# A change to a kernel

A Trainium2 kernel in raw Bass for eight cores. Each change is traced through the code before it is run; then its result is given, and at the end why.

## The inputs

From the reference program:

~~~python
kernel_name = 'mk_seq_postln_d1_jaxref_1024_db65d4'
def setup_inputs(seed: int = 0):
    np.random.seed(seed)
    _w = jnp.asarray
    def _L0_attn_setup():
        import jax, jax.numpy as jnp
        import numpy as np
        key = jax.random.key(seed)
        kx, kf = jax.random.split(key)
        x = jax.random.normal(kx, (4, 8192, 1024), dtype=jnp.float32)
        filt = jax.random.normal(kf, (2048,), dtype=jnp.float32)
        return {'x': x, 'filt': filt}
    _L0_attn_in = _L0_attn_setup()
    def _L0_ffn_setup():
        import jax, jax.numpy as jnp
        import numpy as np
        D_IN, D_HID = (1024, 4096)
        def _ternary(key, shape):
            return jax.random.randint(key, shape, -1, 2).astype(jnp.float32)
        def _tlin(x, w, s):
            return jnp.einsum('bsi,oi->bso', x, w) * s
        key = jax.random.key(seed)
        ks = jax.random.split(key, 12)
        inv = lambda fan: 1.0 / np.sqrt(fan).astype(np.float32)
        return {'x': jax.random.normal(ks[0], (4, 2048, D_IN), dtype=jnp.float32), 'w1_w': _ternary(ks[1], (D_HID, D_IN)), 'w1_s': jax.random.uniform(ks[2], (D_HID,), dtype=jnp.float32) * inv(D_IN), 'w2_w': _ternary(ks[3], (D_HID, D_IN)), 'w2_s': jax.random.uniform(ks[4], (D_HID,), dtype=jnp.float32) * inv(D_IN), 'h1_w': _ternary(ks[5], (D_HID, D_HID)), 'h1_s': jax.random.uniform(ks[6], (D_HID,), dtype=jnp.float32) * inv(D_HID), 'h2_w': _ternary(ks[7], (D_HID, D_HID)), 'h2_s': jax.random.uniform(ks[8], (D_HID,), dtype=jnp.float32) * inv(D_HID), 'w3_w': _ternary(ks[9], (D_IN, D_HID)), 'w3_s': jax.random.uniform(ks[10], (D_IN,), dtype=jnp.float32) * inv(D_HID)}
    _L0_ffn_in = _L0_ffn_setup()
    _d = {
        "L0_attn_x": _L0_attn_in["x"],
        "L0_attn_filt": _L0_attn_in["filt"],
        "L0_ffn_w1_w": _L0_ffn_in["w1_w"],
        "L0_ffn_w1_s": _L0_ffn_in["w1_s"],
        "L0_ffn_w2_w": _L0_ffn_in["w2_w"],
        "L0_ffn_w2_s": _L0_ffn_in["w2_s"],
        "L0_ffn_h1_w": _L0_ffn_in["h1_w"],
        "L0_ffn_h1_s": _L0_ffn_in["h1_s"],
        "L0_ffn_h2_w": _L0_ffn_in["h2_w"],
        "L0_ffn_h2_s": _L0_ffn_in["h2_s"],
        "L0_ffn_w3_w": _L0_ffn_in["w3_w"],
        "L0_ffn_w3_s": _L0_ffn_in["w3_s"],
    }
    _x0 = _d["L0_attn_x"]
    _d["L0_attn_x"] = jax.random.normal(jax.random.fold_in(jax.random.key(seed), 1), (4, 4096, 1024), dtype=_x0.dtype)
    del _x0
    return _d
~~~

## The kernel

This version passes the check below. Parts that the changes do not touch are left out, as marked.

~~~python
import numpy as np
import contextlib
import concourse.bass as bass
import concourse.mybir as mybir
from concourse.bass_utils import run_bass_kernel_spmd
F32 = mybir.dt.float32
BF16 = mybir.dt.bfloat16
AF = mybir.ActivationFunctionType
ALU = mybir.AluOpType
TOK = 2048
D = 1024
HID = 4096
L = 2048
NT = TOK // 128
NCH = 32
NP = 2
TP = TOK // NP
TH = TP // 2
NTP = TP // 128
NOG = HID // 128
NIC = D // 128
NB = 16
NSLOT = 3
GSLOT = 6
HST = NB * 4
KPASS = NOG + 2 * HST
G11, G12, G21, G22 = 0, 1, 2, 3
TS = 9
GP1, GP5, GP6, GP2, GP7, GP4, GP3 = ((2 * i + 1, 2 * i + 2) for i in range(7))
NGG = 14
U11, U12, U22 = 1, 2, 9
V11, V12, V22 = 0, 2, 3
XT = (10, 8)
S4, S3, S1, S7 = 4, 5, 6, 7
S6 = (8, 10)
NARR = 11
W3CELL = ((1, 0), (9, 0), (4, 0), (5, 0), (6, 0), (9, 1), (9, 2), (9, 3),
          (7, 0), (1, 1), (4, 1), (5, 1), (6, 1), (7, 1), (1, 2), (4, 2))
YCELL = ((7, 3), (4, 3), (5, 2), (6, 2), (7, 2), (5, 3), (6, 3), (1, 3))
NM = 8
NG = 4
NSTG = 6
NSL = 11
NF = 18
NXF = 3
WARM = 20
SLOT_P = {("Z", 3): 0, ("Z", 2): 1, ("Z", 1): 2, ("Z", 0): 9, ("P", 3): 3, ("P", 2): 4,
          ("P", 1): 5, ("P", 0): 6, ("Q", 2): 7, ("Q", 1): 10, ("Q", 0): 8}
SLOT_AB = {("A", 7): 3, ("B", 6): 7, ("A", 6): 1, ("B", 5): 2, ("A", 5): 9, ("B", 4): 10,
           ("A", 4): 8, ("B", 3): 4, ("A", 3): 5, ("B", 2): 6, ("A", 2): 0, ("B", 1): 7,
           ("A", 1): 3, ("B", 0): 2, ("A", 0): 1, ("B", 7): 0}
SLOT = {**SLOT_P, **SLOT_AB, ("Q", 3): 0}
def chunk_of(n, h):
    return 2 * (2 * NM - 1 - n) + h
def build_nc():
    nc = bass.Bass("TRN2", target_bir_lowering=False)
    x_h = nc.dram_tensor("x", [NCH * 128, D], F32, kind="ExternalInput").ap()
    F_h = nc.dram_tensor("Ft", [128, NF, 128], F32, kind="ExternalInput").ap()
    w12_h = nc.dram_tensor("w12", [NOG, 128, 2048], F32, kind="ExternalInput").ap()
    h1_h = nc.dram_tensor("h1", [HST, 128, 2048], F32, kind="ExternalInput").ap()
    h2_h = nc.dram_tensor("h2", [HST, 128, 2048], F32, kind="ExternalInput").ap()
    w3_h = nc.dram_tensor("w3", [16, 128, 2048], F32, kind="ExternalInput").ap()
    scl_h = nc.dram_tensor("scl", [128, 4 * NOG], F32, kind="ExternalInput").ap()
    s3b_h = nc.dram_tensor("s3b", [128, D], F32, kind="ExternalInput").ap()
    out_h = nc.dram_tensor("out", [TOK, D], F32, kind="ExternalOutput").ap()
    x1b_h = nc.dram_tensor("x1b", [TOK, D], BF16, kind="Internal").ap()
    x1f_h = nc.dram_tensor("x1f", [TOK, D], F32, kind="Internal").ap()
    es = contextlib.ExitStack()
    sem = lambda name: es.enter_context(nc.semaphore(name))
# ... lines 70 to 81 left out
    s_x1T = [sem(f"s_x1T{i}") for i in range(4)]
    s_res = [sem(f"s_res{i}") for i in range(NTP)]
    s_out = [sem(f"s_out{i}") for i in range(NTP)]
    s_eps = sem("s_eps")
    s_fp = sem("s_fp")
# ... lines 87 to 103 left out
    s_comb = sem("s_comb")
    s_y = sem("s_y")
    s_yn = sem("s_yn")
    s_hi = sem("s_hi")
# ... lines 108 to 123 left out
    s_step = sem("s_step")
    s_pw3 = sem("s_pw3")
    sb = lambda name, shape, dt: es.enter_context(nc.sbuf_tensor(name, shape, dt))
    eps = sb("eps", [128, 1], F32)
    warm = sb("warm", [128, 1], F32)
    bsw = sb("bsw", [128, NTP, 12], F32)
    scl = sb("scl_sb", [128, 4 * NOG], F32)
    bst = [sb(f"bst{i}", [128, 12], F32) for i in range(2)]
    mv = [sb(f"mv{i}", [128, 4], F32) for i in range(2)]
    mvc = [sb(f"mvc{i}", [128, 6], F32) for i in range(4)]
    pp = [es.enter_context(nc.psum_tensor(f"pp{i}", [128, 1024], F32)) for i in range(4)]
    es_conv = contextlib.ExitStack()
    cb = lambda name, shape, dt: es_conv.enter_context(nc.sbuf_tensor(name, shape, dt))
# ... lines 137 to 139 left out
    Fall = es_f.enter_context(nc.sbuf_tensor("Fst", [128, NF, 128], F32))
# ... lines 141 to 151 left out
    Wf = es_f.enter_context(nc.sbuf_tensor("Wf", [128, 2, 6, 128], F32))
# ... lines 153 to 163 left out
    ws = es_ws.enter_context(nc.sbuf_tensor("ws", [128, 2, 2560], BF16))
    es_ws.close()
    es_gs = contextlib.ExitStack()
    gsb = es_gs.enter_context(nc.sbuf_tensor("gsb", [128, 2, 1024], BF16))
    gsa = es_gs.enter_context(nc.sbuf_tensor("gsa", [128, 3, 1024], BF16))
    es_gs.close()
    s3b = sb("s3b_sb", [128, D], F32)
    sb("ws_rest", [128, 1536], F32)
    es_v = contextlib.ExitStack()
    Rf = es_v.enter_context(nc.sbuf_tensor("Rf", [128, NARR, 4, D], F32))
    es_v.close()
    R = sb("R", [128, NARR, NB, TH], BF16)
# ... lines 176 to 181 left out
    def slot_of(k):
        j = k % KPASS
        if j >= NOG:
            return (j - NOG) % NSLOT
        r = j // 2
        return 2 * (r if r < 2 else (0, 2, 1)[(r - 2) % 3]) + j % 2
    def loaded(k):
        return 16 * len([u for u in range(k + 1) if slot_of(u) == slot_of(k)])
    def before(k):
        last = [u for u in range(k) if slot_of(u) == slot_of(k)]
        return last[-1] if last else None
# ... lines 193 to 206 left out
    zero = xe[9][:, 0, 0, 0:512]
    def bank(n):
        return pp[n % 8 // 2][:, (n % 2) * 512:(n % 2 + 1) * 512]
    def load_o1(m):
        return NM - 1 - m
    def load_o(m):
        return NM + 2 * (NM - 1 - m)
    def load_e(m):
        return load_o(m) + 1
    def lands(i):
        return 16 * len([u for u in range(2, i + 1) if u % NSTG == i % NSTG])
    def raw(i):
        return stg[i % NSTG]
    def home(kind, i):
        if kind in "ZP":
            return raw(load_o1(2 * i + 1))
        if kind == "Q":
            return raw(load_o1(2 * i + 2))
        return raw(load_o(i) if kind == "A" else load_e(i + 1))
    def parts(kind, i):
        e = xe[SLOT[kind, i]]
        return e[:, 0, :, :], e[:, 1, :, :]
    def y1_home(n):
        return x1f[n // 2 % NXF] if n % 2 == 0 else Pb[NM - 1 - n // 2]
    def filt(r, k):
        return 16 if k == 4 else k // 2 * 8 + (0, 2, 1, 3)[r] * 2 + k % 2
    def last_step(p, q):
        return (p + 1) * 2 * HST - 3 + q
    def tensor_program(t):
        def product(pair, fh, fl, e, c, first, stop, chained=False, halves=range(2)):
            h, l = e[0][:, c, :], e[1][:, c, :]
            for g in halves:
                o = slice(g * 512, (g + 1) * 512)
                t.matmul(pair[:, o], fh, h[:, o], start=first, stop=False, skip_group_check=chained)
                t.matmul(pair[:, o], fh, l[:, o], start=False, stop=False, skip_group_check=chained)
                mm = t.matmul(pair[:, o], fl, h[:, o], start=False, stop=stop, skip_group_check=chained)
            return mm
        def wtap(pair, f, kh, e, c, first, stop, chained=False, halves=range(2)):
            last = 17 if f >= 4 else 16
            fh, fl = (Fh[:, last, :], Fl[:, last, :]) if kh == 2 else (Wh[:, kh, f, :], Wl[:, kh, f, :])
            return product(pair, fh, fl, e, c, first, stop, chained, halves)
        def w_tile(pair, kind, n, taps, chained=False, only=(0, 1, 2)):
            live = [(kh, c) for kh in range(min(taps, NG - n) - 1, -1, -1) for c in range(2) if kh < 2 or c == 0]
            for i, (kh, c) in enumerate(live):
                if kh not in only:
                    continue
                if kh == 0 and c == 0:
                    t.wait_ge(s_lo, split_no[kind, n])
                f = {"Z": 4 + c, "Q": 2 * c + 1, "P": 2 * c}[kind]
                mm = wtap(pair, f, kh, parts(kind, n + kh), c, i == 0 and not chained, i == len(live) - 1, chained)
            return mm
        def ab_tile(m, kind):
            q = 2 * (NM - 1 - m) + (kind == "A")
            if q < 2:
                t.wait_ge(s_pev, 4)
                t.wait_ge(s_podd, 2)
            elif q < 4:
                t.wait_ge(s_pev, 5)
                t.wait_ge(s_podd, 3)
# ... lines 266 to 269 left out
            for i, (k, c) in enumerate(live):
                if k == 0 and c == 0:
                    t.wait_ge(s_lo, split_no[kind, m])
                f = filt(r + c, k)
                mm = product(pp[q % 4], Fh[:, f, :], Fl[:, f, :], parts(kind, m + k), c, i == 0, i == len(live) - 1)
            mm.then_inc(s_ab, 1)
        t.wait_ge(s_zero, 1)
        for i in range(WARM):
# ... lines 278 to 290 left out
        for g in range(2):
            t.wait_ge(s_lo, split_no["Z", 3, 1, g])
            mm = wtap(pp[1], 2, 0, z3, 1, False, True, halves=[g])
        mm.then_inc(s_zb, 1)
        t.wait_ge(s_fp, 4)
        wtap(pp[0], 5, 0, z3, 1, False, False)
# ... lines 297 to 301 left out
        for c in range(2):
            t.wait_ge(s_lo, split_no["P", 3, c])
            mm = wtap(pp[0], 2 * c, 0, parts("P", 3), c, False, c == 1)
        mm.then_inc(s_zp, 1)
        for i in range(4):
            t.matmul(pp[2][:, 0:512], zero[:, 0:128], zero, start=False, stop=False, skip_group_check=True)
        for n in (2, 1, 0):
            a, b = pp[n % 2 * 2 ^ 2], pp[(n % 2 * 2 ^ 2) + 1]
            if n == 1:
                t.wait_ge(s_pev, 2)
                t.wait_ge(s_fneg, 1)
            elif n == 0:
                t.wait_ge(s_pev, 3)
            only = (0,) if n == 2 else (0, 1, 2)
# ... lines 316 to 325 left out
        for p in range(NP):
            for i in range(4):
                t.wait_ge(s_x1T[i], 16 * (p + 1))
            for r in range(NB):
# ... lines 330 to 333 left out
                X, Y, W = ([bank(6 * r + i + w) for w in range(2)] for i in (0, 4, 2))
                def x1T(ic, rows):
                    return R[:, XT[p], 2 * ic + rows, :]
                def tsum(i):
                    return lambda ic: R[:, TS, 4 * i + ic, :]
                def bank_free(i):
                    if p == 0:
                        t.wait_ge(s_take, 13 + i // 2)
                    else:
                        t.wait_ge(s_y, p * 16 - 8 + i + 1)
                def half(bk, a, w, rhs, first=True):
                    for ic in range(4):
                        o = w * 512 + ic * 128
                        mm = t.matmul(bk[w], a[:, o:o + 128], rhs(ic), start=first and ic == 0,
                                      stop=ic == 3, skip_group_check=not first)
                    mm.then_inc(s_gp, 1)
                b11, b21, b22 = lambda ic: x1T(ic, 0), lambda ic: x1T(4 + ic, 0), lambda ic: x1T(4 + ic, 1)
                t.wait_ge(s_wq[slot_of(k)], loaded(k))
                if r < 2:
# ... lines 353 to 379 left out
                for w in range(2):
                    t.wait_ge(s_gt, 6 * n + 3 + w)
                    half(X, wa[:, 1024:2048], w, tsum(2), False)
                for w in range(2):
                    t.wait_ge(s_gt, 6 * n + 5 + w)
                    half(X, wb[:, 1024:2048], w, tsum(3), False)
                for w in range(2):
                    t.wait_ge(s_gc, 4 * n + 1 + w)
                    half(W, sc, w, b22, False)
            for l in range(2):
                for r in range(NB):
                    rr = l * NB + r
                    n = p * 2 * NB + rr
                    for q in range(4):
                        st = 4 * n + q
                        k = p * KPASS + NOG + rr * 4 + q
                        h = slots[slot_of(k)]
                        e = ws[:, (st + 1) % 2, :]
                        t.wait_ge(s_wq[slot_of(k)], loaded(k))
                        products = (
                            (h[:, 1536:2048], S4), (h[:, 0:512], S3), (e[:, 0:512], S1),
                            (e[:, 1024:1536], G11 if l == 0 else U11), (e[:, 512:1024], G22 if l == 0 else U22),
                            (e[:, 2048:2560], S7), (e[:, 1536:2048], S6[p]))
                        if rr == 0:
                            t.wait_ge(s_gsum, p * 13 + min(4 * q + 4, 13))
                        for j, (w, a) in enumerate(products):
                            if q == 0:
                                if rr == 0:
                                    g = p * NB + NB - 1
                                    sem, count = ((s_silu, 4 * g - 3), (s_g, 4 * g - 3), (s_silu, 4 * g + 3), (s_g, 4 * g + 3),
                                                  (s_gc, 4 * g + 3), (s_gc, 4 * g + 4), (s_silu, 4 * g + 1))[j]
                                    t.wait_ge(sem, count)
                                elif j == 0:
                                    if rr == 1:
                                        t.wait_ge(s_g, (p + 1) * 4 * NB)
                                    else:
                                        t.wait_ge(s_comb, 5 * (n - 1))
                                elif j <= 2:
                                    t.wait_ge(s_copy, 2 * (n - 1) + j)
                                else:
                                    t.wait_ge(s_comb, 5 * (n - 1) + j - 2)
                            if j == 2:
                                t.wait_ge(s_wsum, st + 1)
                            if l == 1 and r == 0:
                                t.wait_ge(s_usum, (p * 4 + q) * 5 + (1, 2, 3, 3, 3, 4, 5)[j])
                            for b in range(4):
                                mm = t.matmul(bank(7 * rr + j), w[:, b * 128:(b + 1) * 128], R[:, a, 4 * q + b, :],
                                              start=q == 0 and b == 0, stop=q == 3 and b == 3)
                            if j == 6:
                                mm.then_inc(s_step, 1)
                            elif q == 3:
                                mm.then_inc(s_prod, 1)
            n = (p + 1) * 2 * NB - 1
            t.wait_ge(s_gelu, 4 * n)
            def w3_room(tl, dh):
                if dh == 1:
                    t.wait_ge(s_y, p * 16 + tl + 1)
                elif tl == 0:
                    t.wait_ge(s_comb, 5 * n)
                elif tl <= 2:
                    t.wait_ge(s_copy, 2 * n + tl)
                else:
                    t.wait_ge(s_comb, 5 * n + tl - 2)
            def w3_mm(tl, dh, ic, first, last):
                va = (V11 if tl < 4 else V12, XT[p] if tl < 4 else V22)
                a, q = W3CELL[dh * 8 + ic // 4]
                mm = t.matmul(bank(tl), R[:, va[ic // NB], ic % NB, (tl % 4) * 128:(tl % 4 + 1) * 128],
                              R[:, a, 4 * q + ic % 4, :], start=first, stop=last)
                if last:
                    mm.then_inc(s_pw3, 1)
            early = [i for i in range(NOG) if i % NB < NB - 1]
            for tl in range(4):
                w3_room(tl, 0)
            for c in range(8):
                t.wait_ge(s_w3[c], 16 * (p + 1))
                for tl in range(4):
                    for ic in early:
                        if ic // 4 == c:
                            w3_mm(tl, 0, ic, ic == 0, False)
            t.wait_ge(s_gelu, 4 * n + 4)
            for tl in range(4):
                w3_mm(tl, 0, NB - 1, False, False)
                w3_mm(tl, 0, NOG - 1, False, True)
            for dh in range(2):
                for tl in range(4 if dh == 0 else 0, NTP):
                    w3_room(tl, dh)
                    for ic in range(NOG):
                        if dh == 1 and tl == 0 and ic % 4 == 0:
                            t.wait_ge(s_w3[8 + ic // 4], 16 * (p + 1))
                        w3_mm(tl, dh, ic, ic == 0, ic == NOG - 1)
    def vector_program(v):
        def w_filter0(c):
            f = slice(2 * c, 2 * c + 2)
            v.drain()
            v.tensor_sub(Wf[:, 0, f, :], Fst[:, 4 * c:4 * c + 2, :], Fst[:, 4 * c + 2:4 * c + 4, :])
            v.drain()
            v.tensor_copy(Wh[:, 0, f, :], Wf[:, 0, f, :])
            v.drain()
            v.tensor_sub(Wl[:, 0, f, :], Wf[:, 0, f, :], Wh[:, 0, f, :]).then_inc(s_fp, 1)
        def q_filter0(c):
            v.tensor_sub(Wf[:, 0, 4 + c, :], Wf[:, 0, 2 * c + 1, :], Wf[:, 0, 2 * c, :])
            v.drain()
            v.tensor_copy(Wh[:, 0, 4 + c, :], Wf[:, 0, 4 + c, :])
            v.drain()
            v.tensor_sub(Wl[:, 0, 4 + c, :], Wf[:, 0, 4 + c, :], Wh[:, 0, 4 + c, :]).then_inc(s_fp, 1)
        def w_filter1():
            v.wait_ge(s_fld[2], 16)
            for c in range(2):
                v.tensor_sub(Wf[:, 1, 2 * c:2 * c + 2, :], Fst[:, 8 + 4 * c:10 + 4 * c, :], Fst[:, 10 + 4 * c:12 + 4 * c, :])
            v.drain()
            v.tensor_sub(Wf[:, 1, 4:6, :], Wf[:, 1, 1:4:2, :], Wf[:, 1, 0:4:2, :]).then_inc(s_fd, 1)
        def w_low1():
            v.wait_ge(s_fc, 1)
            v.drain()
            v.tensor_sub(Wl[:, 1, :, :], Wf[:, 1, :, :], Wh[:, 1, :, :]).then_inc(s_fw, 1)
        def last_low():
            v.wait_ge(s_fc, 2)
            v.tensor_sub(Fl[:, 16, :], Fst[:, 16, :], Fh[:, 16, :]).then_inc(s_fd, 1)
        def low_filter():
            v.wait_ge(s_fhi, 1)
            v.tensor_sub(Fl[:, 0:16, :], Fst[:, 0:16, :], Fh[:, 0:16, :]).then_inc(s_flo, 1)
        def lo(kind, i, c=slice(None), g=None):
            e, d = parts(kind, i)
            o = slice(None) if g is None else slice(g * 512, (g + 1) * 512)
            key = (kind, i) + (() if isinstance(c, slice) else (c,)) + (() if g is None else (g,))
            v.wait_ge(s_hi, split_no[key])
            v.tensor_sub(d[:, c, o], home(kind, i)[:, c, o], e[:, c, o]).then_inc(s_lo, 1)
        def p_sum3(c):
            v.wait_ge(s_xsec[c], 16)
            v.tensor_add(raw(0)[:, c, :], raw(0)[:, c, :], raw(1)[:, c, :]).then_inc(s_sum, 1)
        def add_pair(i, j):
            v.drain()
            v.tensor_add(raw(i)[:], raw(i)[:], raw(j)[:]).then_inc(s_sum, 1)
        def landed(i):
            v.wait_ge(s_xld[i % NSTG], lands(i))
        def q_sum(n):
            add_pair(load_o1(2 * n + 2), load_o1(2 * n + 1))
        def p_sum(n):
            landed(load_o1(2 * n))
            add_pair(load_o1(2 * n + 1), load_o1(2 * n))
        def b_sum(m):
            landed(load_o(m))
            add_pair(load_e(m + 1), load_o(m))
        def a_sum(m):
            if m == NM - 1:
                landed(load_o(m))
            landed(load_e(m))
            add_pair(load_o(m), load_e(m))
        def p_odd(n):
            v.wait_ge(s_zb, 4 - n)
            v.wait_ge(s_snap, 3 - n)
            b = pp[(n % 2 * 2 ^ 2) + 1]
            v.tensor_sub(Pb[2 * n + 1][:], b[:], snap[n % 2][:]).then_inc(s_podd, 1)
        def take(n):
            m, y1 = NM - 1 - n // 2, y1_home(n)
            v.wait_ge(s_ab, n + 1)
            v.drain()
            if n % 2 == 0:
                if m % 2 == 0 or m == NM - 1:
# ... lines 539 to 545 left out
        def stats(n):
            src, b = y1_home(n), bst[n % 2]
            v.drain()
            v.bn_stats(b[:, 0:6], src[:, 0:512])
            v.bn_stats(b[:, 6:12], src[:, 512:1024])
            v.drain()
            v.bn_aggr(mvc[n % 4][:, 0:2], b[:]).then_inc(s_var, 1)
        def normal(n):
            m, y1 = mvc[n % 4], y1_home(n)
            v.wait_ge(s_rstd, n + 1)
            v.tensor_scalar(y1[:], y1[:], m[:, 0:1], m[:, 3:4], ALU.subtract, ALU.mult).then_inc(s_x1n, 1)
        def x1_sums(p, h):
            B11, B12, B21, B22 = (R[:, XT[p], 8 * i + 4 * h + j:8 * i + 4 * h + 4:2, :] for i in range(2) for j in range(2))
            T = [R[:, TS, 4 * i + 2 * h:4 * i + 2 * h + 2, :] for i in range(4)]
            f = tmp[1].rearrange("p (a b) -> p a b", a=2)
            v.drain()
            v.tensor_sub(f, B12, B11)
            v.tensor_sub(T[0], B12, B11)
            v.tensor_sub(T[2], B22, B12)
            v.drain()
            v.tensor_sub(f, B22, f)
            v.drain()
            v.tensor_copy(T[1], f)
            v.tensor_sub(T[3], B21, f).then_inc(s_tsum, 1)
        def gate_wsum(p, r):
            n, k = p * NB + r, p * KPASS + 2 * r
            wa, wb = slots[slot_of(k)], slots[slot_of(k + 1)]
            a11, a21, a12, a22 = wa[:, 0:1024], wa[:, 1024:2048], wb[:, 0:1024], wb[:, 1024:2048]
            sa, sd, sc = gs[r % 2]
            if r >= 2:
                v.wait_ge(s_gp, NGG * (n - 2) + GP3[1])
            elif p == 0:
                v.wait_ge(s_ab, 14 + 2 * r)
            else:
                v.wait_ge(s_pw3, p * 16 - 8)
                if r == 1:
                    v.wait_ge(s_out[0], 32 * p)
            v.wait_ge(s_wq[slot_of(k)], loaded(k))
            v.wait_ge(s_wq[slot_of(k + 1)], loaded(k + 1))
            v.drain()
            v.tensor_add(sa, a21, a22)
            v.drain()
            v.tensor_sub(a21, a11, a21)
            v.tensor_sub(sd, sa, a11)
            v.drain()
            v.tensor_sub(sc, a12, sd).then_inc(s_gw, 1)
        v.memset(zero, 0.0).then_inc(s_zero, 1)
# ... lines 593 to 651 left out
        x1_sums(0, 1)
        gate_wsum(0, 0)
        take(NT - 2)
        stats(NT - 2)
        normal(NT - 2)
        take(NT - 1)
        def wsum(st):
            k = st // (2 * HST) * KPASS + NOG + st % (2 * HST)
            h, e = slots[slot_of(k)], ws[:, (st + 1) % 2, :]
            quad = lambda a, b: h[:, a * 512:b * 512]
            v.wait_ge(s_wq[slot_of(k)], loaded(k))
            if st % (2 * HST) < 2:
                v.wait_ge(s_gp, NGG * (st // (2 * HST) * NB + NB - 2 + st % (2 * HST)) + GP3[1])
            else:
                v.wait_ge(s_step, st - 1)
            v.tensor_add(e[:, 0:512], quad(0, 1), quad(3, 4))
            h4 = h[:].rearrange("p (a b c) -> p a b c", a=2, b=2)
            v.tensor_add(e[:, 512:1536].rearrange("p (a c) -> p a c", a=2), h4[:, :, 0, :], h4[:, :, 1, :])
            v.tensor_sub(e[:, 1536:2560], quad(2, 4), quad(0, 2)).then_inc(s_wsum, 1)
        def usum(p, q):
            b = slice(4 * q, 4 * q + 4)
            v.wait_ge(s_gelu, 4 * (p * 2 * NB + 4 * q + 4))
            v.wait_ge(s_step, p * 2 * HST + HST - 3 + q)
            u21 = XT[p]
            v.tensor_sub(R[:, S4, b, :], R[:, u21, b, :], R[:, U11, b, :]).then_inc(s_usum, 1)
            v.tensor_sub(R[:, S3, b, :], R[:, U12, b, :], R[:, U22, b, :]).then_inc(s_usum, 1)
            v.tensor_add(R[:, S1, b, :], R[:, U11, b, :], R[:, U22, b, :]).then_inc(s_usum, 1)
            v.tensor_add(R[:, S7, b, :], R[:, u21, b, :], R[:, U22, b, :]).then_inc(s_usum, 1)
            v.tensor_add(R[:, S6[p], b, :], R[:, U11, b, :], R[:, U12, b, :]).then_inc(s_usum, 1)
        def combine(n, rr):
            m4, m3, m1, m2, m5, m7, m6 = (bank(7 * rr + j) for j in range(7))
            v.wait_ge(s_copy, 2 * n + 1)
            if rr > 0:
                v.wait_ge(s_gelu, 4 * n)
            v.wait_ge(s_prod, 6 * n + 3)
            v.tensor_add(ta, c4, m1)
            v.wait_ge(s_copy, 2 * n + 2)
            v.tensor_add(tbb, c3, m1).then_inc(s_comb, 1)
            v.wait_ge(s_prod, 6 * n + 4)
            v.tensor_add(c4, c4, m2)
            v.drain()
            v.tensor_sub(tbb, tbb, m2).then_inc(s_comb, 1)
            v.wait_ge(s_prod, 6 * n + 5)
            v.tensor_add(c3, c3, m5)
            v.tensor_sub(ta, ta, m5).then_inc(s_comb, 1)
            v.drain()
            v.wait_ge(s_prod, 6 * n + 6)
            v.tensor_sub(ta, ta, m7).then_inc(s_comb, 1)
            v.wait_ge(s_step, 4 * n + 4)
            v.tensor_add(tbb, tbb, m6).then_inc(s_comb, 1)
        def gate(n, i, h, og, arr, b, c):
            v.wait_ge(s_silu, 4 * n + i)
            v.scalar_tensor_tensor(R[:, arr, b, :], h, scl[:, NOG + og:NOG + og + 1], c,
                                   ALU.mult, ALU.mult).then_inc(s_g, 1)
        def add_w(n, r, c, copy, w, group):
            v.wait_ge(s_gt, 6 * n + copy + w)
            v.wait_ge(s_gp, NGG * n + group[w])
            v.tensor_add(c, c, bank(6 * r + 2 + w)).then_inc(s_gc, 1)
        def gate_end(p, r):
            n = p * NB + r
            add_w(n, r, c4, 3, 0, GP3)
            add_w(n, r, e0[p], 3, 1, GP3)
            v.drain()
            gate(n, 4, e0[p], r, G12, r, c4)
        def gate_sums(p, b):
            if b == 0 and p == 0:
                for i in range(NXF):
                    v.wait_ge(s_x1fst[i], 16 * ((NM - 1 - i) // NXF + 1))
                for i in range(3):
                    v.wait_ge(s_x1bst[i], 16 * ((NT - 1 - i) // 3 + 1))
                for i in range(4):
                    v.wait_ge(s_pbst[i], 16)
            if b == 0 and p > 0:
                for tl in range(NTP):
                    v.wait_ge(s_out[tl], 32 * p)
            sums_of(p, b)
        def sums_of(p, b):
            v.drain()
            v.tensor_sub(R[:, S4, b, :], R[:, G21, b, :], R[:, G11, b, :])
            v.tensor_sub(R[:, S3, b, :], R[:, G12, b, :], R[:, G22, b, :])
            v.tensor_add(R[:, S1, b, :], R[:, G11, b, :], R[:, G22, b, :])
            v.tensor_add(R[:, S7, b, :], R[:, G21, b, :], R[:, G22, b, :])
            v.tensor_add(R[:, S6[p], b, :], R[:, G11, b, :], R[:, G12, b, :]).then_inc(s_gsum, 1)
        v.wait_ge(s_scl, 16)
        for p in range(NP):
            for r in range(NB):
                n = p * NB + r
                if r > 0:
                    gate_end(p, r - 1)
                elif p == 0:
                    stats(NT - 1)
                if r + 1 < NB:
                    gate_wsum(p, r + 1)
                else:
                    wsum(p * 2 * HST)
                if 0 < r <= 12:
                    gate_sums(p, r - 1)
                if n == 0:
                    normal(NT - 1)
                v.wait_ge(s_gp, NGG * n + GP2[1])
                gate(n, 1, bank(6 * r + 5), r, G11, r, c3)
                add_w(n, r, e1[p], 5, 0, GP5)
                add_w(n, r, ta, 5, 1, GP5)
                v.drain()
                gate(n, 2, ta, NB + r, G22, r, e1[p])
                v.wait_ge(s_gp, NGG * n + GP4[1])
                gate(n, 3, bank(6 * r + 1), NB + r, G21, r, tbb)
            gate_end(p, NB - 1)
            for rr in range(2 * NB):
                for q in range(4):
                    st = (p * 2 * NB + rr) * 4 + q
                    if st + 1 < (p + 1) * 2 * HST:
                        wsum(st + 1)
                    if rr == 0 and q == 0:
                        sums_of(p, slice(12, 16))
                    if rr == NB - 1 and q in (1, 2):
                        usum(p, q - 1)
                    if rr == NB and q in (0, 1):
                        usum(p, q + 2)
                combine(p * 2 * NB + rr, rr)
            v.wait_ge(s_s3b, 16 * (p + 1))
            for dh in range(2):
                cols = slice(dh * 512, (dh + 1) * 512)
                for tl in range(NTP):
                    m = p * 16 + dh * NTP + tl
                    if dh == 0:
                        v.wait_ge(s_res[tl], 16 * (p + 1))
                    if p + 1 < NP and dh == 1 and tl in (2, 4):
                        if tl == 2:
                            for i in range(4):
                                v.wait_ge(s_x1T[i], 16 * (p + 2))
                            gate_wsum(p + 1, 0)
                        x1_sums(p + 1, (tl - 2) // 2)
                    v.wait_ge(s_pw3, m + 1)
                    z = (ta, tbb)[m % 2] if m % 16 >= 14 else (c4, c3)[m % 2]
                    v.tensor_mul(z, bank(tl), s3b[:, cols]).then_inc(s_y, 1)
                    v.drain()
                    v.tensor_add(y[tl][:, cols], y[tl][:, cols], z)
                    v.drain()
                    v.bn_stats(bsw[:, tl, 6 * dh:6 * dh + 6], y[tl][:, cols])
                    if dh == 1:
                        n = NT + p * NTP + tl
                        m = mv[n % 2]
                        v.drain()
                        v.bn_aggr(m[:, 0:2], bsw[:, tl, :]).then_inc(s_var, 1)
                        v.wait_ge(s_rstd, n + 1)
                        for h in range(2):
                            hc = slice(h * 512, (h + 1) * 512)
                            v.tensor_scalar(y[tl][:, hc], y[tl][:, hc], m[:, 0:1], m[:, 3:4],
                                            ALU.subtract, ALU.mult).then_inc(s_yn, 1)
    def scalar_program(s):
        def hi(kind, i, c=slice(None), o=slice(None)):
            e, _ = parts(kind, i)
            s.activation(e[:, c, o], home(kind, i)[:, c, o], AF.Copy).then_inc(s_hi, 1)
        def hi_z(n):
            i = load_o1(2 * n + 1)
            s.wait_ge(s_xld[i % NSTG], lands(i))
            hi("Z", n)
        def hi_sum(kind, i, sem=None, count=0):
            s.wait_ge(s_sum, sum_no[kind, i])
            if sem is not None:
                s.wait_ge(sem, count)
            hi(kind, i)
        def p_even(n):
            s.wait_ge(s_zp, 4 - n)
            s.activation(Pb[2 * n][:], pp[0 if n == 3 else n % 2 * 2 ^ 2][:], AF.Copy).then_inc(s_pev, 1)
        def snap_q(n):
            s.wait_ge(s_zq, 3 - n)
            if n == 0:
                s.wait_ge(s_podd, 1)
            s.activation(snap[n % 2][:], pp[n % 2 * 2 ^ 2][:], AF.Copy).then_inc(s_snap, 1)
        def rstd(n):
            m = mv[n % 2]
            s.wait_ge(s_var, n + 1)
            s.activation(m[:, 2:3], m[:, 1:2], AF.Ln, bias=eps[:])
            s.drain()
            s.activation(m[:, 3:4], m[:, 2:3], AF.Exp, scale=-0.5).then_inc(s_rstd, 1)
        def conv_rstd(n):
            m = mvc[n % 4]
            s.wait_ge(s_var, n + 1)
            s.activation(m[:, 2:3], m[:, 1:2], AF.Ln, bias=eps[:])
            s.drain()
            s.activation(m[:, 3:4], m[:, 2:3], AF.Exp, scale=-0.5).then_inc(s_rstd, 1)
        def norm(n):
            conv_rstd(n)
            to_bf16(n)
        def to_bf16(n):
            y1 = y1_home(n)
            s.wait_ge(s_x1n, n + 1)
            if n >= 3:
                s.wait_ge(s_x1bst[n % 3], 16 * (n // 3))
            s.activation(x1b[n % 3][:], y1[:], AF.Copy).then_inc(s_x1b, 1)
        s.wait_ge(s_eps, 1)
        s.activation(warm[:], eps[:], AF.Copy)
        for c in range(2):
            for g in range(2):
                s.wait_ge(s_xhalf[c][g], 16)
                hi("Z", 3, c, slice(g * 512, (g + 1) * 512))
        s.wait_ge(s_fd, 1)
        s.activation(Wh[:, 1, :, :], Wf[:, 1, :, :], AF.Copy).then_inc(s_fc, 1)
        for c in range(2):
            s.wait_ge(s_sum, sum_no["P", 3, c])
            hi("P", 3, c)
        hi_z(2)
        s.activation(Fh[:, 16, :], Fst[:, 16, :], AF.Copy).then_inc(s_fc, 1)
        hi_sum("Q", 2)
        s.wait_ge(s_zb, 1)
        s.activation(Pb[7][:], pp[1][:], AF.Copy).then_inc(s_pev, 1)
# ... lines 860 to 903 left out
        def gelu(a, r, src, og, l):
            c = (2 + l) * NOG + og
            s.activation(R[:, a, r, :], src, AF.Gelu, scale=scl[:, c:c + 1]).then_inc(s_gelu, 1)
        s.wait_ge(s_scl, 16)
        for p in range(NP):
            for r in range(NB):
                n = p * NB + r
                X, Y = ([bank(6 * r + i + w) for w in range(2)] for i in (0, 4))
                def silu(buf, src, og):
                    s.activation(buf, src, AF.Silu, scale=scl[:, og:og + 1]).then_inc(s_silu, 1)
                def copy(buf, w, group):
                    s.wait_ge(s_gp, NGG * n + group[w])
                    s.activation(buf, X[w], AF.Copy).then_inc(s_gt, 1)
# ... lines 917 to 919 left out
                for w in range(2):
                    if r > 0:
                        s.wait_ge(s_gc, 4 * n - 1 + w)
                    elif p == 0:
                        s.wait_ge(s_take, 15)
                    else:
                        s.wait_ge(s_y, p * 16 - 8 + 5 + w)
                    copy(Y[w], w, GP1)
                if r > 0:
                    s.wait_ge(s_g, 4 * n)
                elif p > 0:
                    s.wait_ge(s_yn, 2 * p * NTP - 4)
                copy(c4, 0, GP6)
                copy(e0[p], 1, GP6)
                if n == 0:
                    conv_rstd(NT - 1)
                elif r == 0:
                    rstd(NT + p * NTP - 1)
                s.wait_ge(s_gp, NGG * n + GP2[0])
                silu(c3, Y[0], r)
                copy(e1[p], 0, GP7)
                if r == 0 and p > 0:
                    s.wait_ge(s_yn, 2 * p * NTP)
                copy(ta, 1, GP7)
                s.wait_ge(s_gc, 4 * n + 1)
# ... lines 945 to 953 left out
            for rr in range(2 * NB):
# ... lines 955 to 958 left out
                s.wait_ge(s_prod, 6 * n + 1)
                s.activation(c4, bank(7 * rr), AF.Copy).then_inc(s_copy, 1)
                s.wait_ge(s_prod, 6 * n + 2)
                s.activation(c3, bank(7 * rr + 1), AF.Copy).then_inc(s_copy, 1)
                s.wait_ge(s_comb, 5 * n + 2)
                gelu(XT[p], r, c4, NB + r, l)
                s.wait_ge(s_comb, 5 * n + 3)
                gelu((U12, V12)[l], r, c3, r, l)
                s.wait_ge(s_comb, 5 * n + 4)
                gelu((U11, V11)[l], r, ta, r, l)
                s.wait_ge(s_comb, 5 * n + 5)
                gelu((U22, V22)[l], r, tbb, NB + r, l)
            for tl in range(NTP - (p + 1 < NP)):
                rstd(NT + p * NTP + tl)
    def sync_program(s):
        def load_pair(i):
# ... lines 975 to 981 left out
            if i == 0:
                for c in range(2):
                    if c == 1:
                        s.dma_start(Fall[:, 5:9, :], F_h[:, 5:9, :]).then_inc(s_fld[1], 16)
                    for g in range(2):
                        o = slice(g * 512, (g + 1) * 512)
                        s.dma_start(raw(i)[:, c, o], src[:, c, o]).then_inc(s_xhalf[c][g], 16)
            elif i == 1:
                for c in range(2):
                    s.dma_start(raw(i)[:, c, :], src[:, c, :]).then_inc(s_xsec[c], 16)
            else:
                s.dma_start(raw(i)[:], src).then_inc(s_xld[i % NSTG], 16)
        def load_behind(i, kind, k):
            s.wait_ge(s_lo, split_no[kind, k])
            load_pair(i)
        def store_tile(n):
            rows = slice(n * 128, (n + 1) * 128)
            s.wait_ge(s_x1b, n + 1)
            s.dma_start(x1b_h[rows, :], x1b[n % 3][:]).then_inc(s_x1bst[n % 3], 16)
            s.wait_ge(s_x1n, n + 1)
            fin = s_x1fst[n // 2 % NXF] if n % 2 == 0 else s_pbst[NM - 1 - n // 2]
            s.dma_start(x1f_h[rows, :], y1_home(n)[:]).then_inc(fin, 16)
        def transpose_x1(p, i):
            rows = slice(p * TP + i * 256, p * TP + (i + 1) * 256)
            for n in (p * NTP + 2 * i, p * NTP + 2 * i + 1):
                s.wait_ge(s_x1bst[n % 3], 16 * (n // 3 + 1))
            s.dma_start(R[:, XT[p], i // 2:NB:2, (i % 2) * 256:(i % 2 + 1) * 256], x1b_h[rows, :], transpose=True).then_inc(s_x1T[i], 16)
        s.dma_start(Fall[:, 0:5, :], F_h[:, 0:5, :]).then_inc(s_fld[0], 16)
        load_pair(0)
# ... lines 1011 to 1037 left out
        for n in range(8, NT):
            store_tile(n)
        for p in range(NP):
            if p == 0:
                for i in range(NXF):
# ... lines 1043 to 1045 left out
            for i in range(8):
                s.wait_ge(s_w3[i], 16 * (p + 1))
            for tl in range(NTP):
                r = (p * NTP + tl) * 128
                s.wait_ge(s_step, last_step(p, YCELL[tl][1]))
                s.dma_start(y[tl], x1f_h[r:r + 128, :]).then_inc(s_res[tl], 16)
            if p + 1 < NP:
                for i in range(4):
                    transpose_x1(p + 1, i)
            for tl in range(NTP):
                r = (p * NTP + tl) * 128
                for h in range(2):
                    hc = slice(h * 512, (h + 1) * 512)
                    s.wait_ge(s_yn, 2 * (p * NTP + tl) + h + 1)
                    s.dma_start(out_h[r:r + 128, hc], y[tl][:, hc]).then_inc(s_out[tl], 16)
        for tl in range(NTP):
            s.wait_ge(s_out[tl], 32 * NP)
    def gpsimd_program(g):
        def load_slot(k, src):
# ... lines 1065 to 1067 left out
            if j == 3:
                if p == 0:
                    g.wait_ge(s_ab, NT - 1)
                else:
                    g.wait_ge(s_out[1], 32 * p)
            elif j in (6, 7):
                if p > 0:
                    g.wait_ge(s_out[j - 1], 32 * p)
                elif j == 6:
                    for i in range(2):
                        g.wait_ge(s_pbst[i], 16)
# ... lines 1079 to 1081 left out
            u = before(k)
            if u is not None:
                p, j = u // KPASS, u % KPASS
                if j < NOG:
                    g.wait_ge(s_gp, NGG * (p * NB + j // 2) + (GP4 if j % 2 else GP7)[1])
                else:
                    g.wait_ge(s_step, p * 2 * HST + j - NOG + 1)
            g.dma_start(slots[slot_of(k)], src).then_inc(s_wq[slot_of(k)], 16)
        g.dma_start(scl[:], scl_h).then_inc(s_scl, 16)
        for p in range(NP):
            k = p * KPASS
            for j in range(NOG):
                load_slot(k + j, w12_h[j, :, :])
            for j in range(HST):
                load_slot(k + NOG + j, h1_h[j, :, :])
            for j in range(HST):
                load_slot(k + NOG + HST + j, h2_h[j, :, :])
            for j, (a, q) in enumerate(W3CELL):
                if j == 8:
                    g.dma_start(s3b[:], s3b_h).then_inc(s_s3b, 16)
                g.wait_ge(s_step, last_step(p, q))
                g.dma_start(R[:, a, 4 * q:4 * q + 4, :], w3_h[j, :, :].rearrange("p (b c) -> p b c", b=4)).then_inc(s_w3[j], 16)
# ... lines 1104 to 1111 left out
def _host_inputs(L0_attn_x, L0_attn_filt, L0_ffn_w1_w, L0_ffn_w1_s, L0_ffn_w2_w,
# ... lines 1113 to 1123 left out
    F = np.where((jj >= 0) & (jj < L), filt[np.clip(jj, 0, L - 1)], np.float32(0)).astype(np.float32)
    F = np.concatenate([np.eye(128, dtype=np.float32)[:, None, :], F], axis=1)
    w12 = np.stack([f32(w).reshape(2, NB, 128, 2, 4, 128) for w in (L0_ffn_w1_w, L0_ffn_w2_w)])
    w12 = w12.transpose(2, 4, 6, 1, 0, 5, 3)
    hid = lambda w: np.ascontiguousarray(f32(w).reshape(2, NB, 128, 2, 4, 4, 128).transpose(1, 4, 6, 0, 3, 5, 2)).reshape(HST, 128, 2048)
    w3 = f32(L0_ffn_w3_w).reshape(2, 512, 8, 4, 128).transpose(0, 2, 4, 3, 1)
    resh = lambda s: f32(s).reshape(-1, 128).T
    common = {
        "Ft": np.ascontiguousarray(F),
        "w12": np.ascontiguousarray(w12).reshape(NOG, 128, 2048),
        "h1": hid(L0_ffn_h1_w),
        "h2": hid(L0_ffn_h2_w),
        "w3": np.ascontiguousarray(w3).reshape(16, 128, 2048),
        "scl": np.ascontiguousarray(np.concatenate(
            [resh(L0_ffn_w1_s), resh(L0_ffn_w2_s), resh(L0_ffn_h1_s), resh(L0_ffn_h2_s)], axis=1)),
        "s3b": np.ascontiguousarray(np.broadcast_to(f32(L0_ffn_w3_s)[None, :], (128, D))),
    }
    in_maps = []
# ... lines 1142 to 1150 left out
def kernel(**inputs):
    in_maps = _host_inputs(**inputs)
    nc = build_nc()
    res = run_bass_kernel_spmd(nc, in_maps, core_ids=list(range(8)))
    out = np.empty((4, 4096, D), np.float32)
    for c in range(8):
        b, h = c // 2, c % 2
        for n in range(NT):
            r = chunk_of(n, h) * 128
            out[b, r:r + 128] = res.results[c]["out"][n * 128:(n + 1) * 128]
    return out
~~~

## The check

Each version is built for the chip and then run in the instruction-level simulator with its race detector on. The run must end, and the outputs must be finite and agree with the reference within bounds. A version can fail by a data race, a semaphore race, a deadlock, NaN or inf, wrong values, a read of memory that it has not written, or a refusal by the build. The simulator fills memory that was never written with NaN and refuses most reads of bytes that still belong to an earlier tile.

## Change 1, to the kernel above

~~~diff
--- before.py
+++ after.py
@@ -447,6 +447,14 @@
                               R[:, a, 4 * q + ic % 4, :], start=first, stop=last)
                 if last:
                     mm.then_inc(s_pw3, 1)
+            def w3_quarter(tl, dh, ic, h):
+                va = (V11 if tl < 4 else V12, XT[p] if tl < 4 else V22)
+                a, q = W3CELL[dh * 8 + ic // 4]
+                cols = slice(256 * h, 256 * h + 256)
+                mm = t.matmul(bank(tl)[:, cols], R[:, va[ic // NB], ic % NB, (tl % 4) * 128:(tl % 4 + 1) * 128],
+                              R[:, a, 4 * q + ic % 4, cols], start=ic == 0, stop=ic == NOG - 1)
+                if ic == NOG - 1:
+                    mm.then_inc(s_pw3, 1)
             early = [i for i in range(NOG) if i % NB < NB - 1]
             for tl in range(4):
                 w3_room(tl, 0)
@@ -463,6 +471,11 @@
             for dh in range(2):
                 for tl in range(4 if dh == 0 else 0, NTP):
                     w3_room(tl, dh)
+                    if p == NP - 1 and dh == 1 and tl == NTP - 1:
+                        for h in range(2):
+                            for ic in range(NOG):
+                                w3_quarter(tl, dh, ic, h)
+                        continue
                     for ic in range(NOG):
                         if dh == 1 and tl == 0 and ic % 4 == 0:
                             t.wait_ge(s_w3[8 + ic // 4], 16 * (p + 1))
@@ -740,11 +753,13 @@
                     gate_end(p, r - 1)
                 elif p == 0:
                     stats(NT - 1)
-                if r + 1 < NB:
+                if r == NB - 1:
+                    wsum(p * 2 * HST)
+                elif not (r == 1):
                     gate_wsum(p, r + 1)
-                else:
-                    wsum(p * 2 * HST)
-                if 0 < r <= 12:
+                if r == 2:
+                    gate_sums(p, 0)
+                if 1 < r <= 12:
                     gate_sums(p, r - 1)
                 if n == 0:
                     normal(NT - 1)
@@ -753,6 +768,8 @@
                 add_w(n, r, e1[p], 5, 0, GP5)
                 add_w(n, r, ta, 5, 1, GP5)
                 v.drain()
+                if r == 1 and r < NB - 1:
+                    gate_wsum(p, r + 1)
                 gate(n, 2, ta, NB + r, G22, r, e1[p])
                 v.wait_ge(s_gp, NGG * n + GP4[1])
                 gate(n, 3, bank(6 * r + 1), NB + r, G21, r, tbb)
@@ -782,11 +799,14 @@
                                 v.wait_ge(s_x1T[i], 16 * (p + 2))
                             gate_wsum(p + 1, 0)
                         x1_sums(p + 1, (tl - 2) // 2)
-                    v.wait_ge(s_pw3, m + 1)
                     z = (ta, tbb)[m % 2] if m % 16 >= 14 else (c4, c3)[m % 2]
-                    v.tensor_mul(z, bank(tl), s3b[:, cols]).then_inc(s_y, 1)
-                    v.drain()
-                    v.tensor_add(y[tl][:, cols], y[tl][:, cols], z)
+                    for h in range(2 if m == 16 * NP - 1 else 1):
+                        o = slice(256 * h, 256 * h + 256) if m == 16 * NP - 1 else slice(0, 512)
+                        to = y[tl][:, dh * 512 + o.start:dh * 512 + o.stop]
+                        v.wait_ge(s_pw3, m + 1 + h)
+                        v.tensor_mul(z[:, o], bank(tl)[:, o], s3b[:, dh * 512 + o.start:dh * 512 + o.stop]).then_inc(s_y, 1)
+                        v.drain()
+                        v.tensor_add(to, to, z[:, o])
                     v.drain()
                     v.bn_stats(bsw[:, tl, 6 * dh:6 * dh + 6], y[tl][:, cols])
                     if dh == 1:
~~~

### Trace

1. The diff, hunk by hunk.
 - Tensor: new `w3_quarter`, a 256-column matmul into `bank(tl)[:, cols]`, incrementing `s_pw3` at its last `ic`.
 - Tensor: for `p == 1, dh == 1, tl == 7`, two column halves of 32 matmuls each replace the 32 full-width ones.
 - Vector gate loop, top: `gate_wsum(p, 2)` leaves the head of trip r = 1, and `gate_sums(p, 0)` moves from r = 1 to r = 2.
 - Vector gate loop, lower: at r = 1 `gate_wsum(p, 2)` now runs after `add_w(... GP5)` and a drain, before `gate(n, 2, ...)`.
 - Vector output loop: for m = 31 the multiply and add run in two halves, waiting `s_pw3` at `m + 1 + h`; `s_y` gets one more increment.

2. Does the split matmul have legal shapes and readable data? `TH = TP // 2` is 512, so `R[:, a, 4*q + ic%4, cols]` is [128, 256]. The weight slice is `3*128:4*128`, and for tl = 7 the arrays are V12 and V22, as before. `W3CELL[8 + ic // 4]` is one of cells 8 to 15, and the waits on `s_w3[8 + ic // 4]` at 32 were executed at tl = 0 of dh = 1, earlier on the same queue. The operands close.

3. Is the accumulation right across the halves? `bank(7)` is `pp[3][:, 512:1024]`, 512 fp32 or 2048 bytes, exactly one PSUM bank. Half 0 starts at ic = 0, adds 31 more, and is complete. Half 1 then starts and clears the written bits of the whole bank. The Trainium skill (PSUM page) says that the clear touches bits and not data, so columns 0:256 keep the finished sums and no later matmul targets them. Values are sound by this account.

4. Semaphore counts. Per p the old `s_pw3` count is 16, so before the last tile it is 31. Half 0 makes it 32 and half 1 makes it 33. Vector at m = 31 waits 32 for h = 0 and 33 for h = 1. Both increments come from the one tensor queue, whose matmuls complete in program order, so neither wait can be met by another source. `s_y` reaches 33 at the end; the largest printed tensor wait on it in p = 1's w3 part is `p*16 + tl + 1` = 24, so the extra increment satisfies nothing early. No hang from these counts.

5. What is running when the first vector half starts? The increment is attached to half 0's last matmul, and the tensor loop goes straight on:
 `for h in range(2): for ic in range(NOG): w3_quarter(tl, dh, ic, h)`.
 Between h = 0 and h = 1 there is no wait. `w3_room(tl, dh)` was called once, before both. Vector, released at 32, issues
 `v.tensor_mul(z[:, o], bank(tl)[:, o], s3b[...])` with o = 0:256. It reads `pp[3][:, 512:768]` over all 128 partitions.
 At that time tensor has 32 matmuls left, writing `pp[3][:, 768:1024]` on all 128 partitions.
 Do these touch the same bank? By step 3, yes: both halves lie in the same 2 KiB bank, and M = 128 covers all four quadrants. The addresses are disjoint, the bank and quadrants are not.

6. Does disjointness of columns save it? The Trainium skill (PSUM page) states that a TensorE write and a VectorE read of one bank and quadrant at once is a PSUM collision, measured also for disjoint columns of the bank; hardware does not stall. Within one bank and quadrant, only an order closes it. The vector read waits solely for half 0; the half 1 matmuls wait for nothing from vector. No line orders the pair. Could vector be late enough that half 1 is already finished? That would need it to be occupied at the release with tile 6: its multiply for m = 30, add, `bn_stats`, `bn_aggr`, the wait on `s_rstd`, and normalisation. Such lateness is not an order, and on other timings the read falls within half 1.

7. How did the old code avoid this? There the single increment for tile 7 was on the last matmul of the bank, and vector read the whole bank after it. The other w3 tiles each use a bank of their own, with reuse guarded by `w3_room` on `s_y`. The new pair is therefore the one place in this part where reader and writer share a bank unordered.

8. Could moving `gate_wsum(p, 2)` deadlock? At r = 1 vector now first waits `s_gp` at `NGG*n + GP2[1]` and GP5 counts of the r = 1 group. Tensor's r = 1 products need slot sums from `gate_wsum(p, 1)`, issued at r = 0. `gate_wsum(p, 2)` waits `s_gp >= NGG*(n-2) + GP3[1]` with its n for r = 2, hence the end of r = 0's products; `gate_end(p, 0)` at the head of r = 1 already waited GP3[1] of r = 0. The slots for k = 4, 5 are 0 and 1, whose reloads wait for GP7 and GP4 of r = 0, also past. `gate(n, 2)` is delayed but does not depend on r = 2's products. Part of tensor's gate code is left out; printed waits give no cycle.

9. Does the moved sum clobber what `gate(n, 2, ta, ..., e1[p])` reads? `gate_wsum` writes `wa`'s a21 and the three `gs[0]` buffers. The definitions of `gs`, `ta` and `e1` are left out, so aliasing cannot be read off here; no printed line shows an overlap. The new place follows a drain, and `gate_wsum` has its own drains before its dependent operations.

10. `gate_sums`: trips now give r = 2 b = 0 and b = 1, then r = 3..12 b = 2..11: twelve increments in the old order, plus `sums_of(p, slice(12, 16))`, thirteen. Tensor's `p*13 + min(4*q + 4, 13)` still fits. b = 0 reads what `gate_end(p, 0)` and r = 0's gates wrote, long past; its waits on stores and `s_out` now come later, which is looser. Closed.

11. The vector halves: m = 31 gives `tbb`, columns 0:256 and 256:512. A drain separates each multiply from its add, h = 1's multiply writes other columns, and the last drain stands before `bn_stats` over all 512 columns. One PSUM input per multiply is legal. Closed.

12. Forecast: counts, values and the gate reorder hold on the printed lines. The fault is in steps 5 and 6: the half 0 `tensor_mul` reads bank 7 while tensor's half 1 may be writing the same bank, with no wait between them. A check that counts PSUM bank conflicts as races should report it there; the residual doubt is that the columns are disjoint and vector may arrive late.

Verdict before the run: it fails with a data race (chance of passing: 22 in 100).

### Result

The version failed with a data race.

~~~text
PsumBankConflict: PSUM bank conflict (core 0): DVE READ(pp3) and the earlier PE WRITE(pp3) both use PSUM bank 7, partitions 0-31, and nothing orders them: the earlier instruction is PE instruction #10963 and engine DVE is only synchronized with PE instructions through #10942.
Prior Instruction I-12685 :  PE Matmult out=[dt.float32@pp3_set+768:[[1024, 128], [1, 256]]] in=[dt.bfloat16@R_set+59648:[[90112, 128], [1, 256]], dt.bfloat16@R_set+27008:[[90112, 128], [1, 128]]] start_tensor_calc=False stop_tensor_calc=False tile_size=(128, 128) tile_position=(0, 0) 
Current Instruction I-17122 : DVE TensorTensor out=[dt.float32@tb_set+1536:[[2048, 128], [1, 256]]] in=[dt.float32@pp3_set+512:[[1024, 128], [1, 256]], dt.float32@s3b_sb_set+512:[[1024, 128], [1, 256]]] op=AluOpType.mult  update:S[s_y]++1
~~~

## Trying a fix

Step 5 of the trace found this fault: PE instruction #10963 is a half 1 matmul of `w3_quarter`, at `pp3` offset 768, and the DVE multiply reads offset 512. Both are in bank 7, while DVE is synchronized only through #10942.

~~~diff
--- before.py
+++ after.py
@@ -452,5 +452,5 @@
                 a, q = W3CELL[dh * 8 + ic // 4]
                 cols = slice(256 * h, 256 * h + 256)
-                mm = t.matmul(bank(tl)[:, cols], R[:, va[ic // NB], ic % NB, (tl % 4) * 128:(tl % 4 + 1) * 128],
+                mm = t.matmul(bank(tl + h)[:, cols], R[:, va[ic // NB], ic % NB, (tl % 4) * 128:(tl % 4 + 1) * 128],
                               R[:, a, 4 * q + ic % 4, cols], start=ic == 0, stop=ic == NOG - 1)
                 if ic == NOG - 1:
@@ -474,4 +474,5 @@
                     if p == NP - 1 and dh == 1 and tl == NTP - 1:
                         for h in range(2):
+                            w3_room(tl + h, dh)
                             for ic in range(NOG):
                                 w3_quarter(tl, dh, ic, h)
@@ -805,5 +806,5 @@
                         to = y[tl][:, dh * 512 + o.start:dh * 512 + o.stop]
                         v.wait_ge(s_pw3, m + 1 + h)
-                        v.tensor_mul(z[:, o], bank(tl)[:, o], s3b[:, dh * 512 + o.start:dh * 512 + o.stop]).then_inc(s_y, 1)
+                        v.tensor_mul(z[:, o], bank(tl + h)[:, o], s3b[:, dh * 512 + o.start:dh * 512 + o.stop]).then_inc(s_y, 1)
                         v.drain()
                         v.tensor_add(to, to, z[:, o])
~~~

Half 1 now uses `bank(8)`, which is bank 0, so the half 0 read of bank 7 meets no matmul. `w3_room(8, 1)` waits for `s_y` at 25, the multiply of m = 24, which was the last reader of bank 0 and needs only `s_pw3` at 25, so no cycle arises. The `s_pw3` counts stay 32 and 33. The residual risk is a later fault hidden so far, such as an alias in the left-out definitions. Chance of passing: 92 in 100.

The patched version passed the check.

The run confirms that half 1 in bank 0, written and read there, removes the conflict, and that the waits end; it was not run on a chip. The patch cures the fault and keeps the early half 0 read and the gate reorder. Half 1 now waits for `s_y` at 25. The new `w3_room` call at h = 0 repeats the wait at 24 and adds no order. No other printed place needs mending.

## Why change 1 failed

The deciding rule is per bank and quadrant, not per address, and the message applies it.

A chip would be harmed where the accesses overlap: the skill page measured errors and wrong reads for a TensorE write against a VectorE read, disjoint columns included.

The trace in hindsight. Step 5 decided it, with step 6 supplying the bank rule for disjoint columns. The counts recheck: `s_pw3` waits of 32 and 33, a largest tensor `s_y` wait in that part of 24 before the patch and 25 after it, slots 0 and 1 for k = 4 and 5, and thirteen `s_gsum` increments. The result settles the doubts in steps 6 and 12: the checker does count disjoint columns of one bank, and it asks for an order, so a vector engine that happens to arrive late does not clear the pair. Steps 8 and 9 rested partly on left-out lines (tensor's gate code, the buffers' definitions); the patched version keeps that gate reorder and passed, which settles those doubts for the simulator only.

To carry over. When a matmul tile is split by columns so that its first part can be read early, check that the parts lie in different PSUM banks, or that a wait orders the read against the later writes. When a part moves to another bank, check that this bank's last reader is waited for.
